# A change to a kernel

A Trainium2 kernel in raw Bass. Each change is traced through the code before it is run; then its result is given, and at the end why.

## The inputs

From the reference program:

~~~python
kernel_name = 'mk_decoder_preln_d2_seqx_r8_70d41b'
~~~

The reference program's inputs, by name, type and shape:

~~~text
x: float32 [64, 128, 128]
ctx_1024: float32 [64, 77, 128]
mask_BxS2_ik0: int32 [64, 77]
L0_attn_w_qkv: float32 [384, 128]
L0_attn_b_qkv: float32 [384]
L0_attn_w_out: float32 [128, 128]
L0_attn_b_out: float32 [128]
L0_xattn_ln_g: float32 [128]
L0_xattn_ln_b: float32 [128]
L0_xattn_Wq: float32 [128, 1024]
L0_xattn_Wkv: float32 [128, 2048]
L0_xattn_Wm: float32 [128, 1024]
L0_xattn_Wo: float32 [1024, 128]
L0_xattn_bo: float32 [128]
L0_ffn_router_w: float32 [8, 128]
L0_ffn_w1: float32 [8, 128, 512]
L0_ffn_b1: float32 [8, 512]
L0_ffn_w2: float32 [8, 512, 128]
L0_ffn_b2: float32 [8, 128]
L1_attn_W1: float32 [128, 512]
L1_attn_b1: float32 [512]
L1_attn_W2: float32 [128, 128]
L1_attn_b2: float32 [128]
L1_attn_gamma: float32 [128]
L1_attn_beta: float32 [128]
L1_xattn_Wq: float32 [128, 128]
L1_xattn_bq: float32 [128]
L1_xattn_Wk: float32 [128, 128]
L1_xattn_bk: float32 [128]
L1_xattn_Wv: float32 [128, 128]
L1_xattn_bv: float32 [128]
L1_xattn_Wo: float32 [128, 128]
L1_xattn_bo: float32 [128]
L1_ffn_w_gate: float32 [352, 128]
L1_ffn_w_up: float32 [352, 128]
L1_ffn_w_down: float32 [128, 352]
~~~

## The kernel

This version passes the check below. Parts that the changes do not touch are left out, as marked.

~~~python
from contextlib import ExitStack
import numpy as np
import concourse.bass as bass
from concourse import mybir
F32 = mybir.dt.float32
BF16 = mybir.dt.bfloat16
I32 = mybir.dt.int32
U32 = mybir.dt.uint32
ALU = mybir.AluOpType
ACT = mybir.ActivationFunctionType
AX = mybir.AxisListType
B, S, D = 64, 128, 128
# ... lines 13 to 17 left out
E, FF = 8, 512
CAP = -(-3 * B * S // (2 * E))
# ... lines 20 to 23 left out
def due(value):
    return not isinstance(value, int) or value > 0
def inside(b):
    return not isinstance(b, int) or 0 <= b < B
class Memory:
# ... lines 29 to 36 left out
    def sbuf(self, name, shape, dt=F32):
        return self.ctx.enter_context(self.nc.sbuf_tensor(f"{self.stage}_{name}", list(shape), dt))
    def psum(self, name, shape, dt=F32):
        return self.ctx.enter_context(self.nc.psum_tensor(f"{self.stage}_{name}", list(shape), dt))
    def sem(self, name):
        self.sems.append(self.nc.alloc_semaphore(f"{self.stage}_{name}"))
        return self.sems[-1]
def over_sequences(eng, step, n=B, head=2, tail=2):
    for b in range(head):
        step(b, b % 2, False)
    with eng.Fori(head // 2, (n - tail) // 2) as j:
        for r in range(2):
            step(2 * j + r, r, False)
    for b in range(n - tail, n):
        step(b, b % 2, b == n - 1)
def load_all(nc, pairs, mem):
    sem = mem.sem("loaded")
# ... lines 54 to 62 left out
    def __init__(self, mem, name="ln"):
        self.stats = mem.sbuf(f"{name}_stats", [128, 2, 6])
        self.mv = mem.sbuf(f"{name}_mean_var", [128, 2, 2])
        self.var_eps = mem.sbuf(f"{name}_var_eps", [128, 2])
        self.rstd = mem.sbuf(f"{name}_rstd", [128, 2])
        self.xn = mem.sbuf(f"{name}_xn", [128, 2, D])
        self.stats_done = mem.sem(f"{name}_stats_done")
        self.moments_done = mem.sem(f"{name}_moments_done")
        self.eps_added = mem.sem(f"{name}_eps_added")
        self.rstd_done = mem.sem(f"{name}_rstd_done")
        self.xn_done = mem.sem(f"{name}_xn_done")
def norm_statistics(dve, ln, x, b, p):
    if due(b - 1):
        dve.wait_ge(ln.xn_done, b - 1)
    dve.bn_stats(ln.stats[:, p], x).then_inc(ln.stats_done, 1)
    dve.wait_ge(ln.stats_done, b + 1)
def norm_moments(dve, ln, p):
    dve.bn_aggr(ln.mv[:, p], ln.stats[:, p]).then_inc(ln.moments_done, 1)
def norm_rsqrt(pool, ln, consts, b, p):
    pool.wait_ge(ln.moments_done, b + 1)
    pool.tensor_tensor(ln.var_eps[:, p:p + 1], ln.mv[:, p, 1:2], consts.eps[:, 0:1], ALU.add)\
        .then_inc(ln.eps_added, 1)
    pool.wait_ge(ln.eps_added, b + 1)
    pool.tensor_tensor(ln.rstd[:, p:p + 1], ln.var_eps[:, p:p + 1], consts.minus_half[:, 0:1], ALU.pow)\
        .then_inc(ln.rstd_done, 1)
def norm_apply(dve, ln, x, b, p):
    dve.wait_ge(ln.rstd_done, b + 1)
    dve.tensor_scalar(ln.xn[:, p], x, ln.mv[:, p, 0:1], ln.rstd[:, p:p + 1], ALU.subtract, ALU.mult)\
        .then_inc(ln.xn_done, 1)
def stage_causal_attention(nc, X, w, consts):
    with ExitStack() as ctx:
        mem = Memory(nc, ctx, "a")
# ... lines 95 to 106 left out
        xT = mem.sbuf("xT", [128, 128])
# ... lines 108 to 122 left out
        pm = mem.psum("pm", [128, 512])
        p_xT, p_v, p_y = pf[:, 0:128], pm[:, 0:128], pm[:, 128:256]
        ready = mem.sem("ready")
        xT_made, xT_copied = mem.sem("xT_made"), mem.sem("xT_copied")
# ... lines 127 to 134 left out
        y_made, y_added, bo_added = mem.sem("y_made"), mem.sem("y_added"), mem.sem("bo_added")
        ln = NormBuffers(mem, "ln")
        with nc.Block() as block:
            @block.tensor
            def _(pe):
                def transpose_x(b, p):
                    pe.wait_ge(ln.xn_done, b + 1)
                    if due(4 * b):
                        pe.wait_ge(turned, 4 * b)
                    pe.transpose(p_xT, ln.xn[:, p], consts.ident[:]).then_inc(xT_made, 1)
# ... lines 145 to 164 left out
                def transposes(b, p, u):
                    n = 4 * b + u
                    if u % 2:
                        pe.wait_ge(pn_odd, 2 * b + u // 2 + 1)
                    else:
                        pe.wait_ge(pn_even, 2 * b + u // 2 + 1)
                    if due(n - 1):
                        pe.wait_ge(prT_made, n - 1)
                    for g in range(NG):
                        last = pe.transpose(tr[:, u % 2, 128 * g:128 * g + 128], pn[:, u % 2, g], consts.ident[:])
                    last.then_inc(tr_made, 1)
# ... lines 176 to 186 left out
                def project_out(b):
                    pe.wait_ge(oT_made, b + 1)
                    pe.wait_ge(vx_made, b + 3 if not isinstance(b, int) else min(b + 3, B))
                    pe.matmul(p_y, oT[:], woT[:], start=True, stop=True).then_inc(y_made, 1)
                def step(b, p, last):
                    first = isinstance(b, int) and b == 0
                    ahead = not isinstance(b, int) or b + 2 < B
# ... lines 194 to 224 left out
            def _(dve):
                def rotate(b, p):
# ... lines 227 to 229 left out
                    for n in range(4):
                        dve.scalar_tensor_tensor(out=turn[:, n], in0=pf[:, 128 * n:128 * n + 128],
                                                 scalar=bias[:, n:n + 1], in1=rope[:, n], op0=ALU.add,
                                                 op1=ALU.mult).then_inc(turned, 1)
# ... lines 234 to 239 left out
                    dve.tensor_tensor(qk[:, p], t[:, :, 0], t[:, :, 1], ALU.add).then_inc(roped, 1)
                def spread_values(b, p):
                    dve.wait_ge(v_made, b + 1)
                    if due(4 * b - 4):
                        dve.wait_ge(pv_made, 4 * b - 4)
                    out = vx[:, p].rearrange("p u (g v d) -> p u v g d", v=NU, d=DH)
                    for u in range(NU):
                        pick = lambda t: t.rearrange("p (g u d) -> p u g d", u=NU, d=DH)[:, u]
                        op = dve.tensor_tensor(out[:, u, u], pick(p_v), pick(bv[:]), ALU.add)
                    op.then_inc(vx_made, 1)
                def lowest(b, u):
                    n = 4 * b + u
                    if due(n - 1):
                        dve.wait_ge(exped, n - 1)
                    dve.wait_ge(scored, n + 1)
                    dve.tensor_reduce(low[:, u % 2], sc[:, u % 2].rearrange("p (g k) -> p g k", g=NG),
                                      AX.X, ALU.min).then_inc(low_found, 1)
# ... lines 257 to 265 left out
                def divide_odd(b, u):
# ... lines 267 to 270 left out
                    dve.tensor_tensor(pn[:, 1, :, 0:128], pr[:, 1],
                                      rec[:, 1].unsqueeze(2).broadcast_to([128, NG, 128]), ALU.mult)\
                        .then_inc(pn_odd, 1)
                def copy_out(b):
                    if due(b):
                        dve.wait_ge(y_made, b)
                    dve.wait_ge(pv_made, 4 * b + 4)
                    dve.tensor_copy(oT[:], po[:, 0:128]).then_inc(oT_made, 1)
                def residual(b):
                    dve.wait_ge(bo_added, b + 1)
# ... lines 281 to 298 stand in the diff
                    divide_odd(b, 3)
                    if inside(b + 1):
                        lowest(b + 1, 1)
                    if inside(b - 1):
                        residual(b - 1)
                    if inside(b + 2):
# ... lines 305 to 310 stand in the diff
                        norm_apply(dve, ln, X[:, b + 3], b + 3, 1 - p)
                    if last:
                        copy_out(b)
                        residual(b)
                dve.tensor_copy(mask[:], mask32[:]).then_inc(ready, 1)
                dve.memset(vx[:], 0.0).then_inc(ready, 1)
                dve.wait_ge(ready, 2)
                for b in (0, 1, 2):
                    norm_statistics(dve, ln, X[:, b], b, b % 2)
                    norm_moments(dve, ln, b % 2)
                    if due(b - 1):
                        dve.wait_ge(xT_made, b - 1)
# ... lines 323 to 332 left out
            def _(act):
                def copy_xT(b):
# ... lines 335 to 338 left out
                    act.wait_ge(xT_made, b + 1)
                    act.activation(xT[:], p_xT, ACT.Copy).then_inc(xT_copied, 1)
# ... lines 341 to 353 left out
                def copy_probs(b, u):
# ... lines 355 to 357 left out
                    act.activation(prT[:, u % 2], tr[:, u % 2].rearrange("p (g k) -> p g k", g=NG),
                                   ACT.Copy).then_inc(prT_made, 1)
                def step(b, p, last):
                    for u in range(NU):
                        if u < 2:
                            exponentials(b, u + 2)
                        elif inside(b + 1):
                            exponentials(b + 1, u - 2)
                        copy_probs(b, u)
                        if u == 1 and inside(b + 2):
                            copy_xT(b + 2)
# ... lines 369 to 374 left out
            def _(pool):
                def spread_keys(b, p, u):
# ... lines 377 to 379 left out
                    pool.tensor_tensor(kx[:, p, u], qk[:, p, 1].unsqueeze(1).broadcast_to([128, NG, 128]),
                                       hsel[:, NG * u:NG * u + NG].unsqueeze(2).broadcast_to([128, NG, 128]),
                                       ALU.mult).then_inc(kx_made, 1)
# ... lines 383 to 390 left out
                def add_bias(b):
                    pool.wait_ge(ln.xn_done, b + 1)
                    pool.tensor_tensor(X[:, b], X[:, b], bo[:], ALU.add).then_inc(bo_added, 1)
# ... lines 394 to 414 left out
def stage_memory_attention(nc, X, w, consts):
    NP = XH // 2
    KN = S + CK
    with ExitStack() as ctx:
        mem = Memory(nc, ctx, "b")
# ... lines 420 to 434 left out
        xT = mem.sbuf("xT", [128, 128])
# ... lines 436 to 450 left out
        pm = mem.psum("pm", [128, 512])
# ... lines 452 to 454 left out
        xT_made, xT_copied = mem.sem("xT_made"), mem.sem("xT_copied")
# ... lines 456 to 461 left out
        y_made, y_added, x_written = mem.sem("y_made"), mem.sem("y_added"), mem.sem("x_written")
        ln = NormBuffers(mem, "ln")
# ... lines 464 to 468 left out
        with nc.Block() as block:
# ... lines 470 to 475 left out
                def step(b, p, last):
                    load(b, p)
# ... lines 478 to 480 left out
                def transpose_x(b, p):
                    pe.wait_ge(ln2.xn_done, b + 1)
                    if due(b - 2):
                        pe.wait_ge(y_added, b - 2)
                    pe.transpose(p_xT, ln2.xn[:, p], consts.ident[:]).then_inc(xT_made, 1)
# ... lines 486 to 519 left out
                def transposes(b, i):
                    n = NP * b + i
                    pe.wait_ge(normed, 2 * n + 2)
                    if due(NP // 2 * b + i // 2):
                        pe.wait_ge(prT_odd if i % 2 else prT_even, NP // 2 * b + i // 2)
                    for h in range(2):
                        for t in range(2):
                            o = 256 * h + 128 * t
                            last = pe.transpose(tr[:, i % 2, o:o + 128], pn[:, i % 2, h, 128 * t:128 * t + 128],
                                                consts.ident[:])
                    last.then_inc(tr_made, 1)
# ... lines 531 to 582 left out
            def _(dve):
                def lowest(b, i):
                    n = NP * b + i
                    if due(n - 1):
                        dve.wait_ge(exped, n - 1)
                    dve.wait_ge(scored, n + 1)
                    dve.tensor_reduce(low[:, i % 2], sc[:, i % 2, 0:2 * KN].rearrange("p (h k) -> p h k", h=2),
                                      AX.X, ALU.min).then_inc(low_found, 1)
# ... lines 591 to 614 left out
                def step(b, p, last):
                    ahead = not isinstance(b, int) or b + 2 < B
# ... lines 617 to 665 left out
            def _(act):
                def copy_xT(b):
                    if due(NC_ * b):
                        act.wait_ge(pj_made, NC_ * b)
                    act.wait_ge(xT_made, b + 1)
                    act.activation(xT[:], p_xT, ACT.Identity, bias=gain[:, 1:2], scale=gain[:, 0:1])\
                        .then_inc(xT_copied, 1)
# ... lines 673 to 712 left out
                def copy_out(b, half):
                    if half == 0:
                        if due(b):
                            act.wait_ge(y_made, b)
                    act.wait_ge(pv_made, NP * b + 4 * half + 4)
                    act.activation(oT[:, 4 * half:4 * half + 4], po[:].rearrange("p (i q) -> p i q", i=4),
                                   ACT.Copy).then_inc(oT_made, 1)
# ... lines 720 to 745 left out
            def _(pool):
                def step(b, p, last):
                    if not isinstance(b, int) or b + 2 < B:
                        norm_rsqrt(pool, ln, consts, b + 2, p)
                        norm_rsqrt(pool, ln2, consts, b + 2, p)
                for b in (0, 1):
                    norm_rsqrt(pool, ln, consts, b, b)
                    norm_rsqrt(pool, ln2, consts, b, b)
                over_sequences(pool, step)
def stage_route(nc, X, w, consts, routed):
    XN, gate, put_slot, get_slot, buf = routed
    EB = E * B
    with ExitStack() as ctx:
        mem = Memory(nc, ctx, "r")
        rwT = mem.sbuf("rwT", [128, E])
        tri = mem.sbuf("tri", [128, 128])
        rank = mem.sbuf("rank", [128, E])
# ... lines 763 to 769 stand in the diff
        top = mem.sbuf("top", [128, B])
        total = mem.sbuf("total", [128, B])
        hit = mem.sbuf("hit", [128, B, E])
        one_hot = mem.sbuf("one_hot", [128, B, E])
        counts = [mem.sbuf("counts0", [128, B + 1, E]), mem.sbuf("counts1", [128, B + 1, E])]
        place = mem.sbuf("place", [128, B, E])
        pos = mem.sbuf("pos", [128, B])
        start = mem.sbuf("start", [128, B])
# ... lines 778 to 784 stand in the diff
        logits_made, logits_copied = mem.sem("logits_made"), mem.sem("logits_copied")
# ... lines 786 to 793 stand in the diff
            def _(sp):
                sp.wait_ge(zeroed, 1)
                for n in range(rows.shape[0]):
# ... lines 797 to 816 stand in the diff
                pe.matmul(p_all[:, 0:EB], ones[:], flat, start=True, stop=True)
# ... lines 818 to 861 stand in the diff
                    op.then_inc(routing, 1)
# ... lines 863 to 869 stand in the diff
                chain(dve.tensor_reduce(total[:], hit[:], AX.X, ALU.add))
                chain(dve.tensor_reduce(top[:], hit[:], AX.X, ALU.max))
                chain(dve.tensor_tensor(hit[:], hit[:], wide(top), ALU.is_equal))
                chain(dve.tensor_tensor(hit[:], hit[:], per_expert(rank), ALU.mult))
                chain(dve.reciprocal(total[:], total[:]))
                chain(dve.tensor_tensor(total[:], total[:], top[:], ALU.mult))
# ... lines 876 to 892 left out
                chain(dve.tensor_tensor(hit[:], one_hot[:], per_expert(base), ALU.mult))
                chain(dve.tensor_reduce(start[:], hit[:], AX.X, ALU.add))
                chain(dve.tensor_scalar(kept[:], pos[:], CAP + 0.5, None, ALU.is_lt))
                chain(dve.tensor_tensor(gate[:], total[:], kept[:], ALU.mult))
                chain(dve.tensor_tensor(slot[:], start[:], pos[:], ALU.add))
                chain(dve.tensor_scalar(kept[:], kept[:], -float(1 << 20), float(1 << 20), ALU.mult, ALU.add))
                chain(dve.tensor_tensor(kept[:], kept[:], slot[:], ALU.add))
                chain(dve.tensor_copy(put_slot[:], kept[:]))
                chain(dve.tensor_scalar(pos[:], pos[:], float(CAP), None, ALU.min))
                chain(dve.tensor_tensor(slot[:], start[:], pos[:], ALU.add))
# ... lines 903 to 914 stand in the diff
                    pool.indirect_dma_start(out=buf, out_offset=bass.IndirectOffsetOnAxis(ap=put_slot[:, b:b + 1], axis=0),
                                            in_=XN[:, b], in_offset=None, bounds_check=E * CAP - 1,
                                            oob_is_err=False).then_inc(scattered, 16)
                pool.wait_ge(scattered, 16 * B)
def stage_experts(nc, w, consts, buf, answers):
    T = 4
    G = CAP // (128 * T)
    NF = FF // 128
    with ExitStack() as ctx:
        mem = Memory(nc, ctx, "e")
# ... lines 925 to 927 left out
        b2 = mem.sbuf("b2", [128, 2, 128])
        xr = mem.sbuf("xr", [128, 2, T, 128])
        xT = mem.sbuf("xT", [128, 2, 512])
        hT = mem.sbuf("hT", [128, 2, NF, 512])
        yr = mem.sbuf("yr", [128, 2, T, 128])
        px = mem.psum("px", [128, 2, 512])
        ph = mem.psum("ph", [128, 4, 512])
        py = mem.psum("py", [128, 2, 512])
        w_loaded = [mem.sem("w_loaded0"), mem.sem("w_loaded1")]
        x_loaded = [mem.sem("x_loaded0"), mem.sem("x_loaded1")]
        xT_made, xT_copied = mem.sem("xT_made"), mem.sem("xT_copied")
        h_made, h_done = mem.sem("h_made"), mem.sem("h_done")
        y_made, y_done = mem.sem("y_made"), mem.sem("y_done")
        stored = [mem.sem("stored0"), mem.sem("stored1")]
        N = 2 * G
# ... lines 943 to 948 left out
        with nc.Block() as block:
            @block.sync
            def _(sp):
                def body(j):
                    for r in range(2):
                        e = 2 * j + r
                        if due(N * (j - 1) + G * (r + 1)):
                            sp.wait_ge(y_made, N * (j - 1) + G * (r + 1))
                        if due(N * (j - 1) + G * (r + 1)):
                            sp.wait_ge(y_done, N * (j - 1) + G * (r + 1))
# ... lines 959 to 962 left out
                        sp.dma_start(b2[:, r], w["e_b2"][e].unsqueeze(0).broadcast_to([128, D])).then_inc(w_loaded[r], 16)
                        for g in range(G):
                            k = G * r + g
                            n = N * j + k
                            if due(n - 1):
                                sp.wait_ge(xT_made, n - 1)
# ... lines 969 to 971 left out
                def store(n, ring):
                    sp.wait_ge(y_done, n + 1)
                    sp.dma_start(y_rows[n], yr[:, ring]).then_inc(stored[ring], 16)
                over_pairs(sp, body)
                store(N * E // 2 - 1, 1)
                for s in stored:
                    sp.wait_ge(s, 16 * (E // 2) * G)
            @block.tensor
            def _(pe):
                def transposes(j, k):
                    n = N * j + k
                    if due(16 * (G * j + k // 2 + 1)):
                        pe.wait_ge(x_loaded[k % 2], 16 * (G * j + k // 2 + 1))
                    if due(n - 1):
                        pe.wait_ge(xT_copied, n - 1)
                    for t in range(T):
                        last = pe.transpose(px[:, k % 2, 128 * t:128 * t + 128], xr[:, k % 2, t], consts.ident[:])
                    last.then_inc(xT_made, 1)
                def up(j, k):
# ... lines 991 to 995 left out
                    pe.wait_ge(xT_copied, n + 1)
# ... lines 997 to 1001 left out
                def down(j, k):
                    n = N * j + k
                    r = (k // G) % 2
                    if due(n - 1):
                        pe.wait_ge(y_done, n - 1)
                    pe.wait_ge(h_done, NF * n + NF)
                    for t in range(T):
                        for f in range(NF):
                            last = pe.matmul(py[:, k % 2, 128 * t:128 * t + 128], hT[:, k % 2, f, 128 * t:128 * t + 128],
                                             w2[:, r, f], start=f == 0, stop=f == NF - 1)
                    last.then_inc(y_made, 1)
                def body(j):
# ... lines 1014 to 1021 stand in the diff
                    for k in range(N):
                        n = N * j + k
                        r = k // G
                        if due(n - 1):
                            act.wait_ge(y_made, n - 1)
                        if k % G == 0:
# ... lines 1028 to 1033 left out
                over_pairs(act, body)
            @block.vector
            def _(dve):
                def copy_xT(j, k):
                    if due(NF * (N * j + k - 1)):
                        dve.wait_ge(h_made, NF * (N * j + k - 1))
                    dve.wait_ge(xT_made, N * j + k + 1)
                    dve.tensor_copy(xT[:, k % 2], px[:, k % 2]).then_inc(xT_copied, 1)
                def body(j):
                    for k in range(N):
                        n = N * j + k
                        copy_xT(j, k)
                        if due(16 * (G * j + k // 2)):
                            dve.wait_ge(stored[k % 2], 16 * (G * j + k // 2))
                        dve.wait_ge(y_made, n + 1)
                        dve.tensor_tensor(yr[:, k % 2], py[:, k % 2].rearrange("p (t d) -> p t d", t=T),
                                          b2[:, k // G].unsqueeze(1).broadcast_to([128, T, 128]), ALU.add)\
                            .then_inc(y_done, 1)
                over_pairs(dve, body)
def stage_combine(nc, X, consts, gate, get_slot, answers):
    with ExitStack() as ctx:
        mem = Memory(nc, ctx, "c")
        RING = 4
        y = mem.sbuf("y", [128, RING, D])
        fetched = [mem.sem(f"fetched{n}") for n in range(RING)]
        added = mem.sem("added")
        with nc.Block() as block:
# ... lines 1061 to 1070 left out
            def _(dve):
                for b in range(B):
                    dve.wait_ge(fetched[b % RING], 16 * (b // RING + 1))
                    dve.scalar_tensor_tensor(out=X[:, b], in0=y[:, b % RING], scalar=gate[:, b:b + 1],
                                             in1=X[:, b], op0=ALU.mult, op1=ALU.add).then_inc(added, 1)
def stage_moe(nc, X, w, consts):
    with ExitStack() as ctx:
        mem = Memory(nc, ctx, "m")
# ... lines 1079 to 1082 left out
        with ExitStack() as ctx2:
            XN = Memory(nc, ctx2, "m").sbuf("XN", [128, B, D])
# ... lines 1085 to 1087 left out
def stage_silu_attention(nc, X, w, consts):
    with ExitStack() as ctx:
        mem = Memory(nc, ctx, "d")
# ... lines 1091 to 1094 left out
        b2 = mem.sbuf("b2", [128, 128])
# ... lines 1096 to 1100 left out
        xT = mem.sbuf("xT", [128, 2, 128])
# ... lines 1102 to 1114 left out
        pm = mem.psum("pm", [128, 512])
        pz = mem.psum("pz", [128, 512])
        py = mem.psum("py", [128, 512])
# ... lines 1118 to 1120 left out
        xT_made, xT_copied = mem.sem("xT_made"), mem.sem("xT_copied")
# ... lines 1122 to 1128 left out
        y_made, y_added, b2_added = mem.sem("y_made"), mem.sem("y_added"), mem.sem("b2_added")
        ln = NormBuffers(mem, "ln")
        ln2 = NormBuffers(mem, "ln2")
        steps = dict(n=B + 2, head=4, tail=6)
        with nc.Block() as block:
            @block.tensor
            def _(pe):
                def transpose_x(b, p):
                    pe.wait_ge(ln.xn_done, b + 1)
                    if due(b):
                        pe.wait_ge(xT_copied, b)
                    pe.transpose(p_xT, ln.xn[:, p], consts.ident[:]).then_inc(xT_made, 1)
                def project_qk(b, p):
                    if due(2 * b):
                        pe.wait_ge(qk_acted, 2 * b)
                    pe.wait_ge(xT_copied, b + 1)
                    pe.matmul(pqk[:, 0:128], w1[:, 2], xT[:, p], start=True, stop=True)
                    pe.matmul(pqk[:, 128:256], w1[:, 3], xT[:, p], start=True, stop=True).then_inc(qk_made, 1)
                def project_uv(b, p):
                    pe.wait_ge(xT_copied, b + 1)
# ... lines 1149 to 1217 left out
            def _(act):
# ... lines 1219 to 1239 left out
                def spread_values(b, p):
                    act.wait_ge(vb_made, b + 1)
                    if due(4 * b - 4):
                        act.wait_ge(pv_made, 4 * b - 4)
                    o = vx[:, p].rearrange("p u (g v d) -> p u v g d", v=NU, d=DH)
                    i = vb[:].rearrange("p (g u d) -> p u g d", u=NU, d=DH)
                    for u in range(NU):
                        op = act.activation(o[:, u, u], i[:, u], ACT.Silu)
                    op.then_inc(vx_made, 1)
# ... lines 1249 to 1353 left out
            def _(pool):
# ... lines 1355 to 1361 left out
                def add_bias(b):
                    pool.wait_ge(ln.xn_done, b + 1)
                    pool.tensor_tensor(X[:, b], X[:, b], b2[:], ALU.add).then_inc(b2_added, 1)
                def step(b, p, last):
                    if inside(b):
                        add_bias(b)
                    if inside(b + 3):
                        norm_rsqrt(pool, ln, consts, b + 3, 1 - p)
                    if inside(b - 1):
                        norm_rsqrt(pool, ln2, consts, b - 1, 1 - p)
                    if inside(b + 2):
                        for u in range(3):
                            spread_queries(b + 2, p, u)
# ... lines 1375 to 1380 left out
def stage_context_attention(nc, X, w, consts):
    KP = 96
    with ExitStack() as ctx:
        mem = Memory(nc, ctx, "f")
# ... lines 1385 to 1399 left out
        xT = mem.sbuf("xT", [128, 128])
# ... lines 1401 to 1415 left out
        pm = mem.psum("pm", [128, 512])
# ... lines 1417 to 1419 left out
        xT_made, xT_copied = mem.sem("xT_made"), mem.sem("xT_copied")
# ... lines 1421 to 1428 left out
        y_made, y_added, bo_added = mem.sem("y_made"), mem.sem("y_added"), mem.sem("bo_added")
        ln = NormBuffers(mem, "ln")
        with nc.Block() as block:
            @block.sync
            def _(sp):
                def step(b, p, last):
                    if due(b - 1):
                        sp.wait_ge(v_made, b - 1)
                    sp.dma_start(cT[:, p], w["ctxT"][b]).then_inc(c_loaded[p], 16)
                over_sequences(sp, step)
            @block.tensor
            def _(pe):
                def transpose_x(b, p):
                    pe.wait_ge(ln.xn_done, b + 1)
                    if due(2 * b):
                        pe.wait_ge(qk_made, 2 * b)
                    pe.transpose(p_xT, ln.xn[:, p], consts.ident[:]).then_inc(xT_made, 1)
# ... lines 1446 to 1489 left out
                def project_out(b):
                    pe.wait_ge(oT_made, b + 1)
                    pe.wait_ge(vx_made, b + 3 if not isinstance(b, int) else min(b + 3, B))
                    pe.matmul(p_y, oT[:], woT[:], start=True, stop=True).then_inc(y_made, 1)
# ... lines 1494 to 1525 left out
            def _(dve):
                def biases(b, p):
                    if due(4 * b - 4):
                        dve.wait_ge(scored, 4 * b - 4)
                    dve.tensor_scalar(neg[:, p], allowed[:, b], 0.5, -NEG, ALU.is_lt, ALU.mult).then_inc(neg_made, 1)
# ... lines 1531 to 1535 left out
                    dve.tensor_scalar(kT[:, p], pf[:, 128:128 + CK], bias[:, 1:2], None, ALU.add).then_inc(qk_made, 1)
                def spread_values(b, p):
                    dve.wait_ge(v_made, b + 1)
                    if due(4 * b - 4):
                        dve.wait_ge(pv_made, 4 * b - 4)
                    out = vx[0:CK, p].rearrange("p u (g v d) -> p u v g d", v=NU, d=DH)
                    pick = lambda t: t.rearrange("p (g u d) -> p u g d", u=NU, d=DH)
                    for u in range(NU):
                        op = dve.tensor_tensor(out[:, u, u], pick(p_v)[:, u], pick(bv[0:CK])[:, u], ALU.add)
                    op.then_inc(vx_made, 1)
                def lowest(b, u):
                    n = 4 * b + u
                    if due(n - 1):
                        dve.wait_ge(exped, n - 1)
                    dve.wait_ge(scored, n + 1)
                    dve.tensor_reduce(low[:, u % 2], sc[:, u % 2, 0:NG * CK].rearrange("p (g k) -> p g k", g=NG),
                                      AX.X, ALU.min).then_inc(low_found, 1)
# ... lines 1553 to 1561 left out
                def divide_odd(b, u):
# ... lines 1563 to 1566 left out
                    dve.tensor_tensor(pn[:, 1, :, 0:CK], pr[:, 1],
                                      rec[:, 1].unsqueeze(2).broadcast_to([128, NG, CK]), ALU.mult)\
                        .then_inc(pn_odd, 1)
                def copy_out(b):
                    if due(b):
                        dve.wait_ge(y_made, b)
                    dve.wait_ge(pv_made, 4 * b + 4)
                    dve.tensor_scalar(oT[:], po[:, 0:128], valid[:, bass.ds(b, 1)], None, ALU.mult).then_inc(oT_made, 1)
                def residual(b):
                    dve.wait_ge(bo_added, b + 1)
# ... lines 1577 to 1594 stand in the diff
                    divide_odd(b, 3)
                    if inside(b + 1):
                        lowest(b + 1, 1)
                    if inside(b - 1):
                        residual(b - 1)
                    if inside(b + 2):
                        biases(b + 2, p)
                    if inside(b + 1):
                        invert(b + 1, 0)
                        lowest(b + 1, 2)
                    if inside(b + 3):
                        dve.wait_ge(xT_made, b + 2)
# ... lines 1607 to 1616 left out
                for b in (0, 1, 2):
                    norm_statistics(dve, ln, X[:, b], b, b % 2)
                    norm_moments(dve, ln, b % 2)
                    if due(b - 1):
                        dve.wait_ge(xT_made, b - 1)
# ... lines 1622 to 1631 left out
            def _(act):
                def copy_xT(b):
                    if due(b):
                        act.wait_ge(proj_made, b)
                    act.wait_ge(xT_made, b + 1)
                    act.activation(xT[:], p_xT, ACT.Copy).then_inc(xT_copied, 1)
# ... lines 1638 to 1650 left out
                def copy_probs(b, u):
# ... lines 1652 to 1654 left out
                    act.activation(prT[0:KP, u % 2], tr[0:KP, u % 2].rearrange("p (g k) -> p g k", g=NG),
                                   ACT.Copy).then_inc(prT_made, 1)
                def step(b, p, last):
                    for u in range(NU):
                        if u < 2:
                            exponentials(b, u + 2)
                        elif inside(b + 1):
                            exponentials(b + 1, u - 2)
                        copy_probs(b, u)
                        if u == 1 and inside(b + 2):
                            copy_xT(b + 2)
# ... lines 1666 to 1672 left out
            def _(pool):
                def spread_keys(b, p, u):
# ... lines 1675 to 1677 left out
                    pool.tensor_tensor(kx[:, p, u], kT[:, p].unsqueeze(1).broadcast_to([128, NG, CK]),
                                       hsel[:, NG * u:NG * u + NG].unsqueeze(2).broadcast_to([128, NG, CK]),
                                       ALU.mult).then_inc(kx_made, 1)
# ... lines 1681 to 1688 left out
                def add_bias(b):
                    pool.wait_ge(ln.xn_done, b + 1)
                    pool.tensor_tensor(X[:, b], X[:, b], bo[:], ALU.add).then_inc(bo_added, 1)
# ... lines 1692 to 1766 left out
def stage_fp4_ffn(nc, X, w, consts):
    TILES = [(0, 128), (128, 128), (256, GI - 256)]
    with ExitStack() as ctx:
        mem = Memory(nc, ctx, "g")
# ... lines 1771 to 1774 left out
        xT = mem.sbuf("xT", [128, 128])
# ... lines 1776 to 1778 left out
        pm = mem.psum("pm", [128, 512])
# ... lines 1780 to 1782 left out
        py = mem.psum("py", [128, 512])
        xT_made, xT_copied = mem.sem("xT_made"), mem.sem("xT_copied")
        gu_made, gated_done, h_done = mem.sem("gu_made"), mem.sem("gated_done"), mem.sem("h_done")
        hT_made, hT_copied = mem.sem("hT_made"), mem.sem("hT_copied")
        y_made, y_added = mem.sem("y_made"), mem.sem("y_added")
        fx, fh = Fp4Buffers(mem, "fx", D), Fp4Buffers(mem, "fh", GI)
        ln = NormBuffers(mem, "ln")
        steps = dict(n=B + 2, head=2, tail=6)
        with nc.Block() as block:
            @block.tensor
            def _(pe):
# ... lines 1794 to 1803 left out
                def down(b, p):
# ... lines 1805 to 1816 left out
                def step(b, p, last):
                    if inside(b + 2):
                        up(b + 2, p)
                    if inside(b - 1):
                        down(b - 1, 1 - p)
# ... lines 1822 to 1843 left out
                def step(b, p, last):
                    if inside(b + 2):
                        copy_xT(b + 2)
                        gate(b + 2, p)
                    if inside(b - 1):
                        copy_hT(b - 1)
# ... lines 1850 to 1895 left out
                def step(b, p, last):
                    if inside(b + 4):
                        norm_rsqrt(pool, ln, consts, b + 4, p)
                    if inside(b + 3):
                        fp4_round(pool, fx, b + 3, 1 - p, xT_made)
                    if inside(b):
                        fp4_round(pool, fh, b, p, hT_made)
# ... lines 1903 to 1907 left out
def fp4_weights(nc, mem, w, wT, wdT, consts, tiles):
# ... lines 1909 to 1913 left out
    made, copied = mem.sem("made"), mem.sem("copied")
# ... lines 1915 to 1952 left out
        self.ident = mem.sbuf("ident", [128, 128])
        self.ident_bf = mem.sbuf("ident_bf", [128, 128], BF16)
        self.eps = mem.sbuf("eps", [128, 1])
        self.set = mem.sem("const_set")
        self.minus_half = mem.sbuf("minus_half", [128, 1])
STAGES = [stage_causal_attention, stage_memory_attention, stage_moe, stage_silu_attention,
          stage_context_attention, stage_fp4_ffn]
def build(nc, w, out):
    with ExitStack() as ctx:
        mem = Memory(nc, ctx, "all")
        w = w | {n: nc.dram_tensor(n, (E * CAP, D), F32, kind="Internal").ap() for n in ("scratch_x", "scratch_y")}
        X = mem.sbuf("X", [128, B, D])
        consts = Consts(mem)
# ... lines 1966 to 1977 left out
        stored = mem.sem("stored")
# ... lines 1979 to 2039 left out
~~~

## The check

Each version is built for the chip and then run in the instruction-level simulator with its race detector on. The run must end, and the outputs must be finite and agree with the reference within bounds. A version can fail by a data race, a semaphore race, a deadlock, NaN or inf, wrong values, a read of memory that it has not written, or a refusal by the build. The simulator fills memory that was never written with NaN and refuses most reads of bytes that still belong to an earlier tile. The race detector takes semaphore waits and drains, with what follows from them, as order. Queue order serves between TensorE's matmuls and transposes, except in the row-tile case below; on another engine it does not order a compute instruction's write after an earlier compute instruction's read, whatever the distance. It also counts as data races, when nothing orders them, two engines on one PSUM bank and 32-partition quadrant, reads included; two matmuls from different row tiles of one tiling mode into one bank and quadrant; and two Pool instructions in which different Q7 cores both read or both write the same 16 partitions, the cores being counted from each operand's start partition. A wait on an engine's compute instruction covers its earlier compute instructions. Most reads of SBUF or PSUM bytes last written under another tensor's name are refused, padding included.

## Change 1, to the kernel above

~~~diff
--- before.py
+++ after.py
@@ -281,18 +281,17 @@
                     dve.wait_ge(y_made, b + 1)
                     dve.tensor_tensor(X[:, b], p_y, X[:, b], ALU.add).then_inc(y_added, 1)
                 def step(b, p, last):
-                    lowest(b, 3)
                     invert(b, 1)
                     divide_odd(b, 1)
+                    lowest(b, 3)
                     if inside(b - 1):
                         copy_out(b - 1)
-                    if inside(b + 1):
-                        spread_values(b + 1, 1 - p)
                     invert(b, 2)
                     if inside(b + 3):
                         norm_statistics(dve, ln, X[:, b + 3], b + 3, 1 - p)
                     if inside(b + 1):
                         lowest(b + 1, 0)
+                        spread_values(b + 1, 1 - p)
                     if inside(b + 3):
                         norm_moments(dve, ln, 1 - p)
                     invert(b, 3)
@@ -305,6 +304,7 @@
                         rotate(b + 2, p)
                     if inside(b + 1):
                         invert(b + 1, 0)
+                    if inside(b + 1):
                         lowest(b + 1, 2)
                     if inside(b + 3):
                         dve.wait_ge(xT_made, b + 2)
@@ -763,7 +763,12 @@
         base = mem.sbuf("base", [128, E])
         load_all(nc, [(rwT[:], w["r_wT"]), (tri[:], w["tri"]), (rank[:], bcast(w["rank"])),
                       (base[:], bcast(w["base"]))], mem)
-        xT = mem.sbuf("xT", [128, 128])
+        NQ = 4
+        stats = mem.sbuf("stats", [128, 2, NQ, 6])
+        mv = mem.sbuf("mean_var", [128, 2, NQ, 2])
+        var_eps = mem.sbuf("var_eps", [128, 2, NQ])
+        rstd = mem.sbuf("rstd", [128, 2, NQ])
+        xT = mem.sbuf("xT", [128, 2, NQ, 128])
         logits = mem.sbuf("logits", [128, B, E])
         zeros = mem.sbuf("zeros", [128, 1024])
         ones = mem.sbuf("ones", [128, 128])
@@ -778,7 +783,7 @@
         kept = mem.sbuf("kept", [128, B])
         slot = mem.sbuf("slot", [128, B])
         pm = mem.psum("pm", [128, 2, 512])
-        pl = mem.psum("pl", [128, 512])
+        pl = mem.psum("pl", [128, 2, 512])
         p_all = mem.psum("p_all", [128, 512])
         p_pos = mem.psum("p_pos", [128, 512])
         xT_made, xT_copied = mem.sem("xT_made"), mem.sem("xT_copied")
@@ -786,8 +791,10 @@
         zeroed, buf_zeroed = mem.sem("zeroed"), mem.sem("buf_zeroed")
         routing, exped, chosen = mem.sem("routing"), mem.sem("exped"), mem.sem("chosen")
         all_counted, placed, scattered = mem.sem("all_counted"), mem.sem("placed"), mem.sem("scattered")
-        slots_made, kept_xn = mem.sem("slots_made"), mem.sem("kept_xn")
-        ln = NormBuffers(mem, "ln")
+        slots_made = mem.sem("slots_made")
+        stats_done, moments_done = mem.sem("stats_done"), mem.sem("moments_done")
+        eps_added, rstd_done, xn_done = mem.sem("eps_added"), mem.sem("rstd_done"), mem.sem("xn_done")
+        groups = dict(n=B // NQ)
         rows = buf.rearrange("(n p m) d -> n p (m d)", p=128, m=1024 // D)
         with nc.Block() as block:
             @block.sync
@@ -797,20 +804,24 @@
                     sp.dma_start(rows[n], zeros[:]).then_inc(buf_zeroed, 16)
             @block.tensor
             def _(pe):
-                def transpose_x(b, p):
-                    if due(b - 1):
-                        pe.wait_ge(xT_copied, b - 1)
-                    pe.wait_ge(ln.xn_done, b + 1)
-                    pe.transpose(pm[:, p, 0:128], ln.xn[:, p], consts.ident[:]).then_inc(xT_made, 1)
-                def step(b, p, last):
+                def transposes(g, p):
+                    if due(g - 1):
+                        pe.wait_ge(xT_copied, g - 1)
+                    pe.wait_ge(xn_done, g + 1)
+                    for i in range(NQ):
+                        last = pe.transpose(pm[:, p, 128 * i:128 * i + 128], XN[:, NQ * g + i], consts.ident[:])
+                    last.then_inc(xT_made, 1)
+                def step(g, p, last):
                     if not last:
-                        transpose_x(b + 1, 1 - p)
-                    pe.wait_ge(xT_copied, b + 1)
-                    if due(b):
-                        pe.wait_ge(logits_copied, b)
-                    pe.matmul(pl[:, 0:E], xT[:], rwT[:], start=True, stop=True).then_inc(logits_made, 1)
-                transpose_x(0, 0)
-                over_sequences(pe, step)
+                        transposes(g + 1, 1 - p)
+                    pe.wait_ge(xT_copied, g + 1)
+                    if due(g - 1):
+                        pe.wait_ge(logits_copied, g - 1)
+                    for i in range(NQ):
+                        made = pe.matmul(pl[:, p, E * i:E * i + E], xT[:, p, i], rwT[:], start=True, stop=True)
+                    made.then_inc(logits_made, 1)
+                transposes(0, 0)
+                over_sequences(pe, step, **groups)
                 pe.wait_ge(zeroed, 2)
                 pe.wait_ge(chosen, 1)
                 flat = one_hot[:].rearrange("p b e -> p (b e)")
@@ -818,44 +829,48 @@
                 pe.matmul(p_pos[:, 0:EB], tri[:], flat, start=True, stop=True).then_inc(all_counted, 1)
             @block.scalar
             def _(act):
-                def step(b, p, last):
-                    if due(b):
-                        act.wait_ge(logits_made, b)
-                    act.wait_ge(xT_made, b + 1)
-                    act.activation(xT[:], pm[:, p, 0:128], ACT.Copy).then_inc(xT_copied, 1)
-                over_sequences(act, step)
+                def step(g, p, last):
+                    if due(g - 1):
+                        act.wait_ge(logits_made, g - 1)
+                    act.wait_ge(xT_made, g + 1)
+                    act.activation(xT[:, p], pm[:, p].rearrange("p (i t) -> p i t", i=NQ), ACT.Copy)\
+                        .then_inc(xT_copied, 1)
+                over_sequences(act, step, **groups)
                 act.wait_ge(routing, 2)
                 act.activation(hit[:], logits[:], ACT.Exp).then_inc(exped, 1)
             @block.vector
             def _(dve):
-                def step(b, p, last):
-                    ahead = not isinstance(b, int) or b + 2 < B
-                    if ahead:
-                        norm_statistics(dve, ln, X[:, b + 2], b + 2, p)
-                    dve.wait_ge(logits_made, b + 1)
-                    dve.tensor_scalar(logits[:, b], pl[:, 0:E], 0.0, None, ALU.add).then_inc(logits_copied, 1)
-                    if ahead:
-                        norm_moments(dve, ln, p)
-                        dve.wait_ge(xT_made, b + 1)
-                        dve.wait_ge(kept_xn, b + 1)
-                        norm_apply(dve, ln, X[:, b + 2], b + 2, p)
+                def statistics(g, p):
+                    for i in range(NQ):
+                        op = dve.bn_stats(stats[:, p, i], X[:, NQ * g + i])
+                    op.then_inc(stats_done, 1)
+                def moments(g, p):
+                    if due(g - 1):
+                        dve.wait_ge(xn_done, g - 1)
+                    dve.wait_ge(stats_done, g + 1)
+                    for i in range(NQ):
+                        op = dve.bn_aggr(mv[:, p, i], stats[:, p, i])
+                    op.then_inc(moments_done, 1)
+                def normalise(g, p):
+                    dve.wait_ge(rstd_done, g + 1)
+                    for i in range(NQ):
+                        op = dve.tensor_scalar(XN[:, NQ * g + i], X[:, NQ * g + i], mv[:, p, i, 0:1],
+                                               rstd[:, p, i:i + 1], ALU.subtract, ALU.mult)
+                    op.then_inc(xn_done, 1)
+                def step(g, p, last):
                     if not last:
-                        keep(b + 1, 1 - p)
-                def keep(b, p):
-                    dve.wait_ge(ln.xn_done, b + 1)
-                    dve.tensor_scalar(XN[:, b], ln.xn[:, p], 1.0, None, ALU.mult).then_inc(kept_xn, 1)
+                        statistics(g + 1, 1 - p)
+                    normalise(g, p)
+                    if not last:
+                        moments(g + 1, 1 - p)
+                    dve.wait_ge(logits_made, g + 1)
+                    dve.tensor_scalar(logits[:, bass.ds(NQ * g, NQ)], pl[:, p, 0:NQ * E].rearrange("p (i e) -> p i e", i=NQ),
+                                      0.0, None, ALU.add).then_inc(logits_copied, 1)
                 dve.memset(zeros[:], 0.0).then_inc(zeroed, 1)
                 dve.memset(ones[:], 1.0).then_inc(zeroed, 1)
-                for b in (0, 1):
-                    norm_statistics(dve, ln, X[:, b], b, b)
-                    norm_moments(dve, ln, b)
-                    if due(b - 1):
-                        dve.wait_ge(xT_made, b - 1)
-                    if due(b - 1):
-                        dve.wait_ge(kept_xn, b - 1)
-                    norm_apply(dve, ln, X[:, b], b, b)
-                keep(0, 0)
-                over_sequences(dve, step)
+                statistics(0, 0)
+                moments(0, 0)
+                over_sequences(dve, step, **groups)
                 done = [0]
                 def chain(op):
                     done[0] += 1
@@ -863,7 +878,7 @@
                     dve.wait_ge(routing, done[0])
                 wide = lambda t: t[:].unsqueeze(2).broadcast_to([128, B, E])
                 per_expert = lambda t: t[:].unsqueeze(1).broadcast_to([128, B, E])
-                dve.wait_ge(logits_copied, B)
+                dve.wait_ge(logits_copied, B // NQ)
                 chain(dve.tensor_reduce(top[:], logits[:], AX.X, ALU.max))
                 chain(dve.tensor_tensor(logits[:], logits[:], wide(top), ALU.subtract))
                 dve.wait_ge(exped, 1)
@@ -903,12 +918,16 @@
                 dve.tensor_copy(get_slot[:], slot[:]).then_inc(slots_made, 1)
             @block.gpsimd
             def _(pool):
-                for b in (0, 1):
-                    norm_rsqrt(pool, ln, consts, b, b)
-                def step(b, p, last):
-                    if not isinstance(b, int) or b + 2 < B:
-                        norm_rsqrt(pool, ln, consts, b + 2, p)
-                over_sequences(pool, step)
+                def step(g, p, last):
+                    if due(g - 1):
+                        pool.wait_ge(xn_done, g - 1)
+                    pool.wait_ge(moments_done, g + 1)
+                    pool.tensor_tensor(var_eps[:, p], mv[:, p, :, 1], consts.eps[:].broadcast_to([128, NQ]), ALU.add)\
+                        .then_inc(eps_added, 1)
+                    pool.wait_ge(eps_added, g + 1)
+                    pool.tensor_tensor(rstd[:, p], var_eps[:, p], consts.minus_half[:].broadcast_to([128, NQ]), ALU.pow)\
+                        .then_inc(rstd_done, 1)
+                over_sequences(pool, step, **groups)
                 pool.wait_ge(slots_made, 1)
                 pool.wait_ge(buf_zeroed, 16 * rows.shape[0])
                 for b in range(B):
@@ -1014,8 +1033,12 @@
                     for k in range(N):
                         transposes(j, k)
                         up(j, k)
-                        down(j, k)
+                        if k > 0:
+                            down(j, k - 1)
+                        elif not (isinstance(j, int) and j == 0):
+                            down(j - 1, N - 1)
                 over_pairs(pe, body)
+                down(E // 2 - 1, N - 1)
             @block.scalar
             def _(act):
                 def body(j):
@@ -1577,18 +1600,17 @@
                     dve.wait_ge(y_made, b + 1)
                     dve.tensor_tensor(X[:, b], p_y, X[:, b], ALU.add).then_inc(y_added, 1)
                 def step(b, p, last):
-                    lowest(b, 3)
                     invert(b, 1)
                     divide_odd(b, 1)
+                    lowest(b, 3)
                     if inside(b - 1):
                         copy_out(b - 1)
-                    if inside(b + 1):
-                        spread_values(b + 1, 1 - p)
                     invert(b, 2)
                     if inside(b + 3):
                         norm_statistics(dve, ln, X[:, b + 3], b + 3, 1 - p)
                     if inside(b + 1):
                         lowest(b + 1, 0)
+                        spread_values(b + 1, 1 - p)
                     if inside(b + 3):
                         norm_moments(dve, ln, 1 - p)
                     invert(b, 3)
~~~

### Trace

1. Hunks in order.
 - Causal attention, DVE `step`: `lowest(b, 3)` moves below `divide_odd(b, 1)`, and `spread_values(b + 1, 1 - p)` moves below `lowest(b + 1, 0)`. Touches `sc`, `low`, `vx`, `pm`; `low_found`, `vx_made`, `scored`. A second `if inside(b + 1)` is only a split.
 - Route, buffers: `NormBuffers` is replaced by `stats`, `mv`, `var_eps`, `rstd` with two slots of NQ = 4. `xT` becomes [128, 2, 4, 128] and `pl` gets two banks. New semaphores are `stats_done`, `moments_done`, `eps_added`, `rstd_done`, `xn_done`; `kept_xn` goes. `groups` gives n = 16.
 - Route, PE: four transposes and four matmuls per group.
 - Route, ACT: one copy per group.
 - Route, DVE: `statistics`, `moments`, `normalise`, writing straight to `XN`; `keep` goes.
 - Route, Pool: one add and one pow per group.
 - Experts, PE: `down` runs one item late, with a final `down(E // 2 - 1, N - 1)`.
 - Context attention, DVE: the same two moves as in causal attention.

2. Causal attention, first move. `lowest(b, 3)` waits `exped` >= 4b+2 and `scored` >= 4b+4. `divide_odd(b, 1)` needs only the exponentials of u = 1, as far as its printed part shows. ACT runs `exponentials(b, 2)`, `copy_probs(b, 0)`, then `exponentials(b, 3)`, so the minimum of u = 3 is wanted only third. Slot 1 of `low` is rewritten after `dve.wait_ge(exped, n - 1)`, which covers the exponentials of u = 1. That line closes the reuse question.

3. Causal attention, second move. Can `spread_values(b + 1)` now be too late? `project_out(b - 1)` waits `vx_made` >= b+2, which is exactly `spread_values(b + 1)`. The latter now stands behind `lowest(b + 1, 0)`, which waits `scored` >= 4b+5. A cycle would exist if PE placed `project_out(b - 1)` before the scores of (b+1, 0). The PE step is left out, so this stays open. As for the bank `pm`, `p_v` and `p_y` share it, and the `vx_made` wait in `project_out` still puts the DVE read of `p_v` before the matmul. The same holds in the context stage.

4. Route, buffer reuse on DVE and Pool. `statistics(g+1)` overwrites the `stats` slot read by `moments(g-1)`. Between them `normalise(g-1)` waited `rstd_done` >= g, which follows Pool's wait on `moments_done` >= g, so the read is over. `moments(g+1)` waits `xn_done` >= g, hence `normalise(g-1)` has finished reading `mv`. Pool group g waits `xn_done` >= g-1, which covers `rstd` reads of group g-2. All three close on those waits.

5. Route, operands and banks. `mv[:, p, :, 1]` is [128, 4], and the two constants broadcast to [128, 4]; all are in SBUF, legal for Pool. PSUM is `pm` 2 + `pl` 2 + `p_all` 1 + `p_pos` 1 = 6 of 8 banks. Four `start=True` matmuls go to disjoint 8-column ranges of one `pl` bank. The Trainium skill's PSUM page says `first_mm` clears bits and not data, and none of these accumulates, so the values stand. `pm` reuse is closed by `xT_copied` >= g-1, and `xT` reuse by `logits_made` >= g-1.

6. Route, progress by hand from group 0. DVE: `statistics(0, 0)` and `moments(0, 0)` give `stats_done` 1 and `moments_done` 1. Pool group 0 adds, raises to the power, and sets `rstd_done` 1. DVE step 0: `statistics(1, 1)`, then `normalise(0, 0)` gives `xn_done` 1. Then `moments(1, 1)` gives `moments_done` 2, and Pool sets `rstd_done` 2. DVE next stands at `dve.wait_ge(logits_made, g + 1)`, with value 1.

7. PE side. `transposes(0, 0)` waits `xn_done` >= 1 and passes; `xT_made` is 1. Step 0 opens with `if not last: transposes(g + 1, 1 - p)`, that is `transposes(1, 1)`. Inside it `pe.wait_ge(xn_done, g + 1)` asks for 2. The matmuls that increment `logits_made` come only after it in the PE stream.

8. Who can raise `xn_done` to 2? Only `normalise(1, 1)`, in DVE step 1, behind the step-0 wait on `logits_made` >= 1. Who can raise `logits_made` to 1? Only PE step 0, behind `xn_done` >= 2. Could another engine break the circle? ACT only makes `xT_copied` 1 and then waits `xT_made` >= 2; Pool waits `moments_done` >= 3. Neither increments either semaphore. The old code applied the norm for b = 0 and 1 in its prologue and b + 2 in the step, so PE's look-ahead was fed. The new prologue has no `normalise` at all. This is a cycle on every schedule.

9. Experts, with G = 1536 / 512 = 3 and N = 6. PE at n = 1 runs `up` with `pe.wait_ge(xT_copied, n + 1)`, asking for 2, before `down(0, 0)`. DVE at k = 0 copies once, then stands at `dve.wait_ge(y_made, n + 1)`, asking for 1, before `copy_xT(0, 1)`. `y_made` comes only from `down`. This is a second cycle of the same kind in a later stage.

10. Weighing. The printed waits of causal attention leave one ordering question open, and that too would end in a hang. The route stage locks at group 0 with PE on `xn_done` >= 2 and DVE on `logits_made` >= 1. Its buffer reuse is otherwise ordered, so no race is expected before it. The expert stage would hang as well if it were reached. The forecast is a deadlock, met first in `stage_route` at the latest.

Verdict before the run: it deadlocks (chance of passing: 2 in 100).

### Result

The version was refused by the build.

~~~text
AssertionError: a register-held lhsT / LDWEIGHTS address is not supported with float32 operands
  line 824, in _: over_sequences(pe, step, **groups)
  line 49, in over_sequences: step(2 * j + r, r, False)
  line 816, in step: transposes(g + 1, 1 - p)
  line 812, in transposes: last = pe.transpose(pm[:, p, 128 * i:128 * i + 128], XN[:, NQ * g + i], consts.ident[:])
~~~

## Trying a fix

The build refuses an fp32 stationary operand whose address sits in a register. Change 1 made `transposes` read `XN[:, NQ * g + i]`. `over_sequences` calls `step(2 * j + r, r, False)` inside `Fori`, so `g + 1` is a register value; the old `ln.xn[:, p]` had a constant slot. A repair must make g a Python integer on PE. Unrolling 16 groups there keeps the direct write to `XN` without a second copy. Steps 8 and 9 found two cycles behind this refusal: `xn_done` >= 2 against `logits_made` >= 1, and `xT_copied` >= 2 against `y_made` >= 1. DVE must take logits, and the expert result, one item late, matching PE's look-ahead. No other printed transpose or matmul has a register-held stationary address.

~~~diff
--- before.py
+++ after.py
@@ -822,5 +822,6 @@
                     made.then_inc(logits_made, 1)
                 transposes(0, 0)
-                over_sequences(pe, step, **groups)
+                for g in range(B // NQ):
+                    step(g, g % 2, g == B // NQ - 1)
                 pe.wait_ge(zeroed, 2)
                 pe.wait_ge(chosen, 1)
@@ -864,4 +865,7 @@
                     if not last:
                         moments(g + 1, 1 - p)
+                    if due(g):
+                        copy_logits(g - 1, 1 - p)
+                def copy_logits(g, p):
                     dve.wait_ge(logits_made, g + 1)
                     dve.tensor_scalar(logits[:, bass.ds(NQ * g, NQ)], pl[:, p, 0:NQ * E].rearrange("p (i e) -> p i e", i=NQ),
@@ -872,4 +876,5 @@
                 moments(0, 0)
                 over_sequences(dve, step, **groups)
+                copy_logits(B // NQ - 1, (B // NQ - 1) % 2)
                 done = [0]
                 def chain(op):
@@ -1063,15 +1068,21 @@
                     dve.wait_ge(xT_made, N * j + k + 1)
                     dve.tensor_copy(xT[:, k % 2], px[:, k % 2]).then_inc(xT_copied, 1)
+                def add_b2(j, k):
+                    n = N * j + k
+                    if due(16 * (G * j + k // 2)):
+                        dve.wait_ge(stored[k % 2], 16 * (G * j + k // 2))
+                    dve.wait_ge(y_made, n + 1)
+                    dve.tensor_tensor(yr[:, k % 2], py[:, k % 2].rearrange("p (t d) -> p t d", t=T),
+                                      b2[:, k // G].unsqueeze(1).broadcast_to([128, T, 128]), ALU.add)\
+                        .then_inc(y_done, 1)
                 def body(j):
                     for k in range(N):
-                        n = N * j + k
                         copy_xT(j, k)
-                        if due(16 * (G * j + k // 2)):
-                            dve.wait_ge(stored[k % 2], 16 * (G * j + k // 2))
-                        dve.wait_ge(y_made, n + 1)
-                        dve.tensor_tensor(yr[:, k % 2], py[:, k % 2].rearrange("p (t d) -> p t d", t=T),
-                                          b2[:, k // G].unsqueeze(1).broadcast_to([128, T, 128]), ALU.add)\
-                            .then_inc(y_done, 1)
+                        if k > 0:
+                            add_b2(j, k - 1)
+                        elif not (isinstance(j, int) and j == 0):
+                            add_b2(j - 1, N - 1)
                 over_pairs(dve, body)
+                add_b2(E // 2 - 1, N - 1)
 def stage_combine(nc, X, consts, gate, get_slot, answers):
     with ExitStack() as ctx:
~~~

With integer groups on PE every `XN` address is constant. PE group g then needs only `normalise(g + 1)`, which no longer stands behind group g's logits. In the experts `copy_xT` of item n precedes the addition for item n - 1, as PE expects. The counts still order each slot's reuse. Risks are the left-out expert SP lines, where a store placed before its load would lock, and the attention moves left open by step 3. Passing is more likely than not. Chance of passing: 72 in 100.

The patched version passed the check.

The run confirms that the refusal is gone and that this schedule ends without a cycle; it was not run on a chip. The patch cures the fault for the check and keeps the direct write to `XN`. It gives up the `Fori` on PE and takes each result one item later. "A repair must make g a Python integer on PE" is too strong: a copy into a slot with a constant address, as the old `ln.xn[:, p]` was, would also meet the rule. "DVE must take logits" is too strong as well: PE could run its matmuls before `transposes(g + 1, 1 - p)`. "needs only `normalise(g + 1)`" omits `pe.wait_ge(xT_copied, g + 1)` and `logits_copied`.

## Why change 1 failed

The Trainium skill's TensorE page gives `out = in.T @ identity`, so the input of a transpose is the stationary operand. That such an operand needs a constant address in float32 is the builder's rule, taken from the message. Before the change, p was a Python integer even inside `Fori`, which protected the operand; `XN` was indexed by the `Fori` variable only on the Vector engine, and Pool's DMA indexed it in a Python loop.

On a chip. The build refuses this version, so no program exists and nothing reaches a chip.

The trace in hindsight. Step 5 is where the check was missed: under "operands and banks" it tested the Pool operands and PSUM ranges, but never the TensorE input. Step 7 walked only `transposes(0, 0)` and `transposes(1, 1)`, both static, and never a middle trip.

Step 10 ranked a deadlock first, though this build refusal precedes any run. The cycles of steps 6 to 9 follow from the printed waits but were not run by themselves. The patched version has neither: DVE now reaches `normalise(g + 1, 1 - p)` having waited for no logits later than those of group g - 1, and in the experts `copy_xT(j, k)` precedes `add_b2(j, k - 1)`. The ordering question left open in step 3 is settled by that version's pass, since the patch does not touch the moved calls.

To carry over. When a change swaps the input of a float32 TensorE transpose or matmul lhsT for a slice indexed by the loop variable, check on a trip inside `Fori` whether its address is still a constant. Do this before tracing semaphores.
